# A change to a kernel

A Trainium2 kernel in raw Bass. Each change is traced through the code before it is run; then its result is given, and at the end why.

## The inputs

From the reference program:

~~~python
kernel_name = 'mk_hybrid_d1_jaxref_r4_33d7ad'
~~~

The reference program's inputs, by name, type and shape:

~~~text
L0_attn_a_x: float32 [8, 1024, 256]
L0_attn_a_wq: float32 [256, 256]
L0_attn_a_bq: float32 [256]
L0_attn_a_wk: float32 [256, 256]
L0_attn_a_bk: float32 [256]
L0_attn_a_wv: float32 [256, 256]
L0_attn_a_bv: float32 [256]
L0_attn_a_wo: float32 [256, 256]
L0_attn_a_bo: float32 [256]
L0_attn_a_w3d: float32 [3, 256]
L0_attn_a_b3d: float32 [3]
L0_attn_b_Wkqv: float32 [16, 256, 48]
L0_attn_b_bkqv: float32 [16, 48]
L0_ffn_W_r: float32 [256, 256]
L0_ffn_W_k: float32 [256, 256]
L0_ffn_W_v: float32 [256, 256]
L0_ffn_mu_r: float32 [256]
L0_ffn_mu_k: float32 [256]
~~~

## The kernel

This version passes the check below. Parts that the changes do not touch are left out, as marked.

~~~python
from contextlib import ExitStack
import concourse.bass as bass
from concourse import mybir
F32 = mybir.dt.float32
BF16 = mybir.dt.bfloat16
ALU = mybir.AluOpType
ACT = mybir.ActivationFunctionType
AX = mybir.AxisListType
P = 128
B, S, C = 8, 1024, 256
H, HD = 16, 16
NT = S // P
NC = C // P
HALF = S // 2
TPH = HALF // P
GH = 4
NG = H // GH
H8 = P // HD
NHT = H // H8
EPS = 1e-5
SCALE = HD ** -0.5
TINY = 1e-18
LOWEST = -3.0e38
VC = C + 4
POS, ONE = C, C + 3
VW = HD + 1
HI, MID, LO = 0, 1, 2
K_SLOTS = (HI, MID, LO, HI, MID, HI)
Q_SLOTS = (HI, HI, HI, MID, MID, LO)
KROWS = HD * len(K_SLOTS)
SROWS = KROWS + 2
MAX_BANKS, EXP_BANKS = 3, 2
STACKS = 3
N_STACK_DMA = 9
KEY_PIECES = [(kt, P * kt, HALF) for kt in range(TPH)] + \
             [(kt, max(HALF, P * kt), S) for kt in range(NT)]
DIAGONAL = [q0 == P * kt for kt, q0, _ in KEY_PIECES]
NTH_DIAGONAL = [sum(DIAGONAL[:m]) for m in range(len(KEY_PIECES))]
QUERY_PIECES = [(i, 0, P * (i + 1)) for i in range(TPH)] + \
               [(i, 0, HALF) for i in range(TPH, NT)] + \
               [(i, HALF, P * (i + 1)) for i in range(TPH, NT)]
NP = len(KEY_PIECES)
assert NP == len(QUERY_PIECES) == 12
NS = NG * NP
LEAD = NP + 2
PIECES = B * NS
SLOTS = PIECES + LEAD + 4
GROUPS = B * NG
X_BUFFERS = 3
XO = 16
QUARTERS = 4 * SLOTS
TURN = 4 * NS
ATT1, FFN2, FFN4, PROJ3 = -44, 50, 82, 114
FIRST = {("att1", 0): -220, ("ffn2", 0): -126, ("proj3", 0): -74,
         ("att1", 1): -28, ("ffn2", 1): 66, ("proj3", 1): 114}
OUTPUT_AT = [4 * (LEAD + TPH + 1) + 1, 4 * (LEAD + NP + 1) + 1]
LN_HALF = {"att1": 8, "ffn2": 16, "ffn4": 16, "proj3": 12}
STAGES = []
for n in range(B + 2):
    if n < B:
        STAGES += [(FIRST.get((s, n), TURN * (n - 1) + at), s, n, 0)
                   for s, at in (("att1", ATT1), ("ffn2", FFN2), ("proj3", PROJ3))]
    if 2 <= n <= B:
        STAGES += [(TURN * (n - 1) + FFN4, "ffn4", n - 2, 0)]
STAGES += [(start + LN_HALF[s], s, n, 1) for start, s, n, _ in STAGES]
STAGES += [(OUTPUT_AT[h] + 4 * NP * (GROUPS - 1) + 10, "ffn4", B - 1, h) for h in range(2)]
STAGES.sort()
LN_AT = {stage[1:]: q for q, stage in enumerate(STAGES)}
FFN_AT = {key: f for f, key in enumerate([stage[1:] for stage in STAGES if stage[1] in ("ffn2", "ffn4")])}
def halves_before(stage, n, h):
    return sum(1 for item in STAGES[:LN_AT[stage, n, h]] if item[1] in ("ffn2", "ffn4"))
PIECE_TIME = [2 + (q1 - q0) // P for _, q0, q1 in KEY_PIECES] + [5, 5, 5]
PIECE_AT = [34 + sum(PIECE_TIME[:p]) for p in range(NP + 4)]
def attended_from(t):
    return t + 2 if t < TPH else TPH + t + 2
JOBS = {"ln": [("tr", c, 12 + c, 1, 1, 2) for c in range(NC)],
        "att1": [("values1", t, 16 + t + TPH * (t // TPH), 1, 1, 2) for t in range(NT)] +
                [("positions", k, 29 + k, 1, 1, 1) for k in range(6)] +
                [("attend", t, PIECE_AT[attended_from(t)] + 2, t // 2 + 1, 1, 2) for t in range(NT)],
        "ffn": [("keys", j, 24 + 2 * j, 2, 1, 1) for j in range(2)] +
               [("receptance", j, 31 + 2 * j, 2, 1, 1) for j in range(2)] +
               [("products", j, 36 + 2 * j, 2, 1, 2) for j in range(2)],
        "proj3": [("project", j, 24 + 3 * j, 2, 1, 1) for j in range(8)] +
                 [("values3", j, 26 + 6 * j, 2, 3, 2) for j in range(4)]}
def stage_jobs(s, n, h):
    jobs = [((name, s, n, h, k), *when) for name, k, *when in JOBS["ln"]]
    body = "ffn" if s in ("ffn2", "ffn4") else s
    if body == "ffn" or h == 0:
        jobs += [((name, s, n, h, k), *when) for name, k, *when in JOBS[body]]
    return jobs
def place():
    parts, delay = [], {}
    for start, s, n, h in STAGES:
        for key, first, count, step, after in stage_jobs(s, n, h):
            delay[key] = after
            parts += [(start + first + step * k, key, k, k == count - 1) for k in range(count)]
    parts.sort(key=lambda part: part[0])
    rows = [(4 * NP * (g + 1) + 1, ("maxima", g)) for g in range(GROUPS)]
    rows += [(OUTPUT_AT[h] + 4 * NP * g + 5, ("output", g, h)) for g in range(GROUPS) for h in range(2)]
    rows.sort()
    quarters, bank, emptied, late = {}, {}, {}, []
    free, before, shift, u = [BEGIN, BEGIN], BEGIN, 0, BEGIN
    while parts or rows:
        while rows and rows[0][0] <= u and min(free) <= u:
            key = rows.pop(0)[1]
            k = free.index(min(free))
            quarters[key], bank[key], emptied[key] = [u], k, u + 2
            free[k] = u + 2
        if parts:
            at, key, k, last = parts[0]
            regained = max(0, shift - max(0, at - before) // 4)
            if at + regained <= u and (k > 0 or min(free) <= u):
                parts.pop(0)
                before, shift = at, max(regained, u - at)
                late.append((at, shift))
                if k == 0:
                    bank[key] = free.index(min(free))
                    free[bank[key]] = NEVER
                    quarters[key] = []
                quarters[key].append(u)
                if last:
                    emptied[key] = free[bank[key]] = u + delay[key]
        u += 1
    return quarters, bank, emptied, late
NEVER = 10 ** 6
BEGIN = STAGES[0][0]
PARTS_AT, BANK, EMPTIED_AT, LATE = place()
BANK[0,], BANK[1,] = 0, 1
END = max(EMPTIED_AT.values()) + 20
WRITTEN_AT = {}
# ... lines 131 to 133 left out
def clock(start):
    return lambda k: WRITTEN_AT[start + k]
P1_AT = [sum(S - P * j for j in range(kt)) for kt in range(NT)]
P1_COLS = sum(S - P * j for j in range(NT))
def bass_hybrid(nc, x, wq, bq, wk, bk, wv, bv, wo, bo, w3d, b3d, wkqv, bkqv, w_r, w_k, w_v,
                mu_r, mu_k, out):
    parts_dram = nc.dram_tensor("parts_dram", [B, 2, NHT, 3, HD, H8, S], BF16, kind="Internal").ap()
    nc.disable_value_cache = True
    with ExitStack() as ctx:
        def sb(name, shape, dt=F32):
            return ctx.enter_context(nc.sbuf_tensor(name, shape, dt))
        def psum(name):
            return ctx.enter_context(nc.psum_tensor(name, [P, HALF], F32))
        def sem(name):
            return ctx.enter_context(nc.semaphore(name))
# ... lines 149 to 164 left out
        BV, MUR, MUK, BKQ = 0, 2, 4, 6
        xs = [sb(f"xs{k}", [P, NT, C]) for k in range(X_BUFFERS)]
        xh = sb("xh", [P, TPH, C])
        xt = sb("xt", [P, NC, XO + S])
        st = sb("st", [P, 2, TPH, 6])
        mv = sb("mv", [P, 2, TPH, 2])
        var_eps = sb("var_eps", [P, 2, TPH])
        rstd = sb("rstd", [P, 2, TPH])
        minus_half = sb("minus_half", [P, TPH])
        vp = sb("vp", [P, NT, VC])
# ... lines 175 to 185 left out
        v3 = [sb(f"v3{k}", [P, NT, H, VW]) for k in range(2)]
        ks = [sb(f"ks{r}", [SROWS, GH, S], BF16) for r in range(STACKS)]
        qs = [sb(f"qs{r}", [SROWS, GH, S], BF16) for r in range(STACKS)]
        piece_max = sb("piece_max", [P, GH, NP])
        neg_max = sb("neg_max", [P, 2, GH, NT], BF16)
# ... lines 191 to 209 left out
        setup_full, setup_taken = sem("setup_full"), sem("setup_taken")
        x_loaded = [[sem(f"x_loaded{k}{h}") for h in range(2)] for k in range(X_BUFFERS)]
        out_stored = [sem(f"out_stored{h}") for h in range(2)]
        ln_step, rstd_ready, xh_ready, tr_full, xt_ready = (
            sem(n) for n in ("ln_step", "rstd_ready", "xh_ready", "tr_full", "xt_ready"))
        v1_full, vp_ready, neg_ready, pb_full, pb_ready = (
            sem(n) for n in ("v1_full", "vp_ready", "neg_ready", "pb_full", "pb_ready"))
        sq_ready, sum_ready, dist2_ready, log_done, dist_done, p1_exp, p1_sel, pv1_full, rinv_done, x1_done = (
            sem(n) for n in ("sq_ready", "sum_ready", "dist2_ready", "log_done", "dist_done", "p1_exp", "p1_sel",
                             "pv1_full", "rinv_done", "x1_done"))
        (diff_done, xr_ready, xk_ready, k_full, r_full, kr_ready, ka_ready, rexp_done, rlog_done,
         th_ready, v_full, tm_ready, x_added) = (
            sem(n) for n in (
                "diff_done", "xr_ready", "xk_ready", "k_full", "r_full", "kr_ready", "ka_ready",
                "rexp_done", "rlog_done", "th_ready", "v_full", "tm_ready", "x_added"))
        kq_full, x32_ready, hi_done, rest_done, mid_done, lo_done, v3_full, v3_ready = (
            sem(n) for n in ("kq_full", "x32_ready", "hi_done", "rest_done", "mid_done", "lo_done",
                             "v3_full", "v3_ready"))
        part_stored = [sem(f"part_stored{k}") for k in range(2)]
        stack_ready = [sem(f"stack_ready{r}") for r in range(STACKS)]
        max_full, max_free, c_step, negmax_ready, negmaxT_full, negmaxT_ready, crow_ready = (
            sem(n) for n in ("max_full", "max_free", "c_step", "negmax_ready", "negmaxT_full",
                             "negmaxT_ready", "crow_ready"))
        s_full, exp_done, sel_done, pv_done, ot_ready, on_full, rsum_done, on_ready, xb_added = (
            sem(n) for n in ("s_full", "exp_done", "sel_done", "pv_done", "ot_ready",
                             "on_full", "rsum_done", "on_ready", "xb_added"))
        o_full = [sem(f"o_full{h}") for h in range(2)]
        third_ready = sem("third_ready")
        rows_of_ones = sem("rows_of_ones")
        stats_seen, p1_seen, exp_seen, scores_seen = (
            sem(name) for name in ("stats_seen", "p1_seen", "exp_seen", "scores_seen"))
        x_tok = x.rearrange("b (t p) c -> b p t c", p=P)
        out_tok = out.rearrange("b (t p) c -> b p t c", p=P)
        def dve_statistics(at, s, n, h):
            dve, q = nc.vector, LN_AT[s, n, h]
            r, src = q % 2, xs[n % X_BUFFERS]
            base = 3 * q
            for t in range(TPH):
                yield at(t)
                if s == "att1":
                    if t == 0:
                        dve.wait_ge(x_loaded[n % X_BUFFERS][h], 16 * (n // X_BUFFERS + 1))
                elif s == "ffn2":
                    dve.wait_ge(x1_done, 8 * n + TPH * h + t + 1)
                elif s == "proj3":
                    dve.wait_ge(x_added, 2 * FFN_AT["ffn2", n, h] + t // 2 + 1)
                elif t == 0:
                    dve.wait_ge(xb_added, 8 * n + 2 * (NG - 1) + h + 1)
                last = dve.bn_stats(st[:, r, t, :], src[:, TPH * h + t, :])
            last.then_inc(ln_step, 1)
            yield at(TPH)
            if q >= 2:
                dve.wait_ge(xh_ready, TPH * (q - 1))
            dve.wait_ge(ln_step, base + 1).then_inc(stats_seen, 1)
            for t in range(TPH):
                last = dve.bn_aggr(mv[:, r, t, :], st[:, r, t, :])
            last.then_inc(ln_step, 1)
            dve.wait_ge(ln_step, base + 2)
            dve.tensor_scalar(var_eps[:, r, :], mv[:, r, :, 1], EPS, None, ALU.add).then_inc(ln_step, 1)
        def pool_normalise(at, s, n, h):
            pool, q = nc.gpsimd, LN_AT[s, n, h]
            r, src = q % 2, xs[n % X_BUFFERS]
            yield at(6)
            pool.wait_ge(ln_step, 3 * q + 3)
            pool.tensor_tensor(rstd[:, r, :], var_eps[:, r, :], minus_half[:, :], ALU.pow).then_inc(rstd_ready, 1)
            pool.wait_ge(rstd_ready, q + 1)
            if q > 0:
                pool.wait_ge(tr_full, 2 * q)
            for t in range(TPH):
                yield at(7 + t)
                pool.tensor_scalar(xh[:, t, :], src[:, TPH * h + t, :], mv[:, r, t, 0:1], rstd[:, r, t:t + 1],
                                   ALU.subtract, ALU.mult).then_inc(xh_ready, 1)
        def act_transposed(at, s, n, h):
            act, q = nc.scalar, LN_AT[s, n, h]
            for c in range(NC):
                yield EMPTIED_AT["tr", s, n, h, c]
                act.wait_ge(tr_full, 2 * q + c + 1)
                if c == 0:
                    if s == "att1":
                        act.wait_ge(v3_full, 4 * n)
                    else:
                        act.wait_ge(v1_full, 8 * (n + 1 if s == "ffn2" else min(n + 3, B)) if s != "proj3" else 0)
                    if halves_before(s, n, h):
                        act.wait_ge(xr_ready, halves_before(s, n, h))
                act.activation(xt[:, c, XO + HALF * h:XO + HALF * (h + 1)],
                               side_of("tr", s, n, h, c)[:, :],
                               ACT.Copy).then_inc(xt_ready, 1)
        def pe_transposed(s, n, h):
            q = LN_AT[s, n, h]
            for c in range(NC):
                yield PARTS_AT["tr", s, n, h, c][0]
                nc.tensor.wait_ge(xh_ready, TPH * (q + 1))
                bank = side_job(("tr", s, n, h, c), xt_ready, 2 * q + c + 1)
                for t in range(TPH):
                    mm = nc.tensor.transpose(bank[:, P * t:P * (t + 1)], xh[:, t, P * c:P * (c + 1)],
                                             ident[:, :])
                mm.then_inc(tr_full, 1)
        def dve_att1(at, n):
            dve = nc.vector
            def values(t):
                dve.wait_ge(v1_full, 8 * n + t + 1)
                dve.tensor_tensor(vp[:, t, 0:C + 3], side_of("values1", "att1", n, 0, t)[:, 0:C + 3], bias_vp[:, :],
                                  ALU.add).then_inc(vp_ready, 1)
            def negate(h):
                dve.wait_ge(vp_ready, 8 * n + TPH * (h + 1))
                if n > 0:
                    dve.wait_ge(p1_exp, NP * n)
                dve.tensor_scalar(neg_pos[:, TPH * h:TPH * (h + 1), :],
                                  vp[:, TPH * h:TPH * (h + 1), POS:POS + 3], -1.0, None,
                                  ALU.mult).then_inc(neg_ready, 1)
            def distance(p):
                kt, q0, q1 = KEY_PIECES[p]
                w = q1 - q0
                dve.wait_ge(sum_ready, NP * n + p + 1)
                dve.wait_ge(third_ready, NP * n + p + 1)
                dve.scalar_tensor_tensor(out=sq[:, p % 2, 0, 0:w], in0=sq[:, p % 2, 0, 0:w],
                                         scalar=TINY, in1=sq[:, p % 2, 2, 0:w],
                                         op0=ALU.max, op1=ALU.add).then_inc(dist2_ready, 1)
            def residual(t):
                bank = side_of("attend", "att1", n, 0, t)
                dve.wait_ge(pv1_full, 8 * n + t + 1)
                dve.reciprocal(rinv1[:, t:t + 1], bank[:, ONE:ONE + 1]).then_inc(rinv_done, 1)
                dve.wait_ge(rinv_done, 8 * n + t + 1)
                res = xs[n % X_BUFFERS][:, t, :]
                dve.scalar_tensor_tensor(out=res, in0=bank[:, 0:C], scalar=rinv1[:, t:t + 1], in1=res,
                                         op0=ALU.mult, op1=ALU.add).then_inc(x1_done, 1)
            for t in range(NT):
                yield EMPTIED_AT["values1", "att1", n, 0, t]
# ... lines 338 to 349 left out
        def act_att1(at, n):
            act = nc.scalar
            def positions(c, h):
                k = 3 * h + c
                act.wait_ge(pb_full, 6 * n + k + 1)
                act.activation(pb[:, c, HALF * h:HALF * (h + 1)], side_of("positions", "att1", n, 0, k)[:, :],
                               ACT.Copy).then_inc(pb_ready, 1)
            def square(p, c):
                kt, q0, q1 = KEY_PIECES[p]
                w = q1 - q0
                if c == 0:
                    act.wait_ge(neg_ready, 2 * n + kt // TPH + 1)
                    act.wait_ge(pb_ready, 6 * n + (3 if q1 <= HALF else 6))
                    act.wait_ge(p1_exp, NP * n + max(0, p - 1))
                    if p == 0 and halves_before("att1", n, 0):
                        act.wait_ge(tm_ready, 2 * halves_before("att1", n, 0))
                mm = act.activation(sq[:, p % 2, c, 0:w], pb[:, c, q0:q1], ACT.Square,
# ... lines 367 to 371 left out
            def transform(p, k):
# ... lines 373 to 379 left out
                elif k == 1:
                    act.wait_ge(log_done, NP * n + p + 1)
                    act.activation(d, d, ACT.Exp, scale=0.5).then_inc(dist_done, 1)
                else:
                    if p == 0:
                        act.wait_ge(pv1_full, 8 * n)
# ... lines 386 to 398 left out
        def pool_att1(at, n):
            pool = nc.gpsimd
            def select(p):
                kt, q0, _ = KEY_PIECES[p]
                block = p1[:, P1_AT[kt]:P1_AT[kt] + P]
                pool.wait_ge(p1_exp, NP * n + p + 1).then_inc(p1_seen, 1)
                pool.affine_select(out=block, in_=block, compare_op=ALU.is_ge, fill=0.0, base=0,
                                   pattern=[[1, P]], channel_multiplier=-1).then_inc(p1_sel, 1)
            for p in range(NP + 2):
                if p >= 2 and DIAGONAL[p - 2]:
                    yield at(PIECE_AT[p])
                    select(p - 2)
# ... lines 411 to 416 left out
        def pe_att1(n):
            pe = nc.tensor
            def values(t):
                if t % TPH == 0:
                    pe.wait_ge(xt_ready, 2 * LN_AT["att1", n, t // TPH] + 2)
                bank = side_job(("values1", "att1", n, 0, t), vp_ready, 8 * n + t + 1)
                for c in range(NC):
                    mm = pe.matmul(bank[:, 0:C + 3], xt[:, c, XO + P * t:XO + P * (t + 1)], wvp[:, c, :],
                                   start=(c == 0), stop=(c == NC - 1))
                mm.then_inc(v1_full, 1)
            def positions(c, h):
                pe.wait_ge(vp_ready, 8 * n + TPH * (h + 1))
                bank = side_job(("positions", "att1", n, 0, 3 * h + c), pb_ready, 6 * n + 3 * h + c + 1)
                for t in range(TPH):
                    mm = pe.transpose(bank[:, P * t:P * (t + 1)],
                                      vp[:, TPH * h + t, POS + c:POS + c + 1].to_broadcast([P, P]),
                                      ident[:, :])
                mm.then_inc(pb_full, 1)
# ... lines 435 to 440 left out
            for t in range(NT):
                yield PARTS_AT["attend", "att1", n, 0, t][0]
                m = t + 1 if t < TPH else TPH + t + 1
                pe.wait_ge(p1_exp, NP * n + m)
                pe.wait_ge(p1_sel, NT * n + t + 1)
# ... lines 446 to 452 left out
        def pool_ffn(at, s, n, h):
            pool, f, src = nc.gpsimd, FFN_AT[s, n, h], xs[n % X_BUFFERS]
            for c in range(NC):
                yield at(17 + c)
# ... lines 457 to 462 left out
                pool.tensor_tensor(xr[:, c, :], xt[:, c, XO + HALF * h:XO + HALF * (h + 1)],
                                   xt[:, c, XO - 1 + HALF * h:XO - 1 + HALF * (h + 1)],
                                   ALU.subtract).then_inc(diff_done, 1)
            for j in range(2):
                yield at(28 + 2 * j)
                pool.wait_ge(kr_ready, 2 * f + j + 1)
                if f > 0:
                    pool.wait_ge(v_full, 2 * f)
                pool.tensor_tensor(ka[:, j, :], kr[:, j, :], kr[:, j, :], ALU.mult).then_inc(ka_ready, 1)
            for j in range(2):
                yield at(41 + 2 * j)
                pool.wait_ge(tm_ready, 2 * f + j + 1)
                pair = src[:, TPH * h + 2 * j:TPH * h + 2 * j + 2, :]
                pool.tensor_tensor(pair, pair, tm[:, 2 * j:2 * j + 2, :], ALU.add).then_inc(x_added, 1)
        def dve_ffn(at, s, n, h):
            dve, f = nc.vector, FFN_AT[s, n, h]
            before = xt[:, :, XO - 1 + HALF * h:XO - 1 + HALF * h + HALF]
            for c in range(NC):
# ... lines 481 to 484 left out
                last = dve.scalar_tensor_tensor(
                    out=xk[:, c, :], in0=xr[:, c, :], scalar=cols[:, MUK + c:MUK + c + 1],
                    in1=before[:, c, :], op0=ALU.mult, op1=ALU.add)
            last.then_inc(xk_ready, 1)
            dve.wait_ge(xk_ready, f + 1)
            for c in range(NC):
                yield at(23 + 2 * c)
                last = dve.scalar_tensor_tensor(
                    out=xr[:, c, :], in0=xr[:, c, :], scalar=cols[:, MUR + c:MUR + c + 1],
                    in1=before[:, c, :], op0=ALU.mult, op1=ALU.add)
            last.then_inc(xr_ready, 1)
            for j in range(2):
# ... lines 497 to 501 left out
                dve.tensor_tensor(tm[:, 2 * j:2 * j + 2, :], th[:, 2 * j:2 * j + 2, :],
                                  side_of("products", s, n, h, j)[:, :].rearrange("p (t c) -> p t c", c=C),
                                  ALU.mult).then_inc(tm_ready, 1)
        def act_ffn(at, s, n, h):
            act, f = nc.scalar, FFN_AT[s, n, h]
            def relu_k(j):
                act.wait_ge(k_full, 2 * f + j + 1)
                if f > 0:
                    act.wait_ge(ka_ready, 2 * f - 1 + j)
                act.activation(kr[:, j, :], side_of("keys", s, n, h, j)[:, :], ACT.Relu).then_inc(kr_ready, 1)
            def sigmoid(j, k):
# ... lines 513 to 520 left out
                elif k == 1:
                    act.wait_ge(rexp_done, job)
                    act.activation(r, r, ACT.Ln, bias=1.0).then_inc(rlog_done, 1)
                else:
                    act.wait_ge(rlog_done, job)
                    act.activation(r, r, ACT.Exp, scale=-1.0).then_inc(th_ready, 1)
# ... lines 527 to 543 left out
                mm.then_inc(k_full, 1)
            for name, lhs, rhs, full, taken, ready, value in (
                    ("receptance", xr, wrT, r_full, rexp_done, xr_ready, f + 1),
                    ("products", ka, wvT, v_full, tm_ready, ka_ready, 2 * f + 2)):
                for j in range(2):
                    job = name, s, n, h, j
                    yield PARTS_AT[job][0]
                    pe.wait_ge(ready, value)
                    bank = side_job(job, taken, 2 * f + j + 1)
                    for t in range(2):
                        yield PARTS_AT[job][t]
                        for c in range(NC):
                            mm = pe.matmul(bank[:, C * t:C * (t + 1)],
                                           lhs[:, c, P * (2 * j + t):P * (2 * j + t + 1)], rhs[:, c, :],
                                           start=(c == 0), stop=(c == NC - 1))
                    mm.then_inc(full, 1)
        def dve_proj3(at, n):
            dve = nc.vector
            for j in range(8):
                r = j % 2
                yield at(24 + 3 * j + 3)
                dve.wait_ge(part_stored[r], 64 * n + 16 * (j // 2))
                dve.wait_ge(x32_ready, 8 * n + j + 1)
                dve.tensor_copy(parts[:, r, HI, :], x32[:, r, :]).then_inc(hi_done, 1)
                yield at(24 + 3 * j + 4)
                dve.wait_ge(hi_done, 8 * n + j + 1)
                dve.tensor_tensor(x32[:, r, :], x32[:, r, :], parts[:, r, HI, :],
                                  ALU.subtract).then_inc(rest_done, 1)
                yield at(24 + 3 * j + 5)
                dve.wait_ge(rest_done, 8 * n + j + 1)
                dve.tensor_copy(parts[:, r, MID, :], x32[:, r, :]).then_inc(mid_done, 1)
        def act_proj3(at, n):
            act = nc.scalar
            for j in range(8):
                yield EMPTIED_AT["project", "proj3", n, 0, j]
                kq, ht = (j // NHT) % 2, j % NHT
                act.wait_ge(kq_full, 8 * n + j + 1)
                act.wait_ge(lo_done, 8 * n + max(j - 1, 0))
                act.activation(x32[:, j % 2, :], side_of("project", "proj3", n, 0, j)[:, :], ACT.Identity,
                               bias=cols[:, BKQ + 2 * kq + ht:BKQ + 2 * kq + ht + 1]).then_inc(x32_ready, 1)
        def pool_proj3(at, n):
            for j in range(8):
                yield at(24 + 3 * j + 6)
                nc.gpsimd.wait_ge(mid_done, 8 * n + j + 1)
                nc.gpsimd.tensor_tensor(parts[:, j % 2, LO, :], x32[:, j % 2, :], parts[:, j % 2, MID, :],
                                        ALU.subtract).then_inc(lo_done, 1)
        def sp_proj3(at, n):
            for j in range(8):
                yield at(24 + 3 * j + 7)
                h, kq, ht = j // 4, (j // NHT) % 2, j % NHT
                nc.sync.wait_ge(lo_done, 8 * n + j + 1)
                nc.sync.dma_start(
                    parts_dram[n, kq, ht].rearrange("r d h n -> (d h) r n")[:, :, HALF * h:HALF * (h + 1)],
                    parts[:, j % 2, :, :]).then_inc(part_stored[j % 2], 16)
        def pe_proj3(n):
            pe = nc.tensor
            for j in range(8):
                h, kq, ht = j // 4, (j // NHT) % 2, j % NHT
                job = "project", "proj3", n, 0, j
                yield PARTS_AT[job][0]
                pe.wait_ge(xt_ready, 2 * LN_AT["proj3", n, h] + 2)
                bank = side_job(job, x32_ready, 8 * n + j + 1)
                for c in range(NC):
                    yield PARTS_AT[job][c]
                    mm = pe.matmul(bank[:, :], wkq[:, c, kq, ht, :, :],
                                   xt[:, c, XO + HALF * h:XO + HALF * (h + 1)],
                                   start=(c == 0), stop=(c == NC - 1))
                mm.then_inc(kq_full, 1)
        def pe_values3(n):
            for j in range(4):
                job = "values3", "proj3", n, 0, j
                yield PARTS_AT[job][0]
                bank = side_job(job, v3_ready, 4 * n + j + 1)
                for t in range(2):
                    yield PARTS_AT[job][t]
                    at = P * (2 * j + t)
                    for c in range(NC):
                        mm = nc.tensor.matmul(bank[:, C * t:C * (t + 1)], xt[:, c, XO + at:XO + at + P],
                                              wv3[:, c, :, :], start=(c == 0), stop=(c == NC - 1))
                mm.then_inc(v3_full, 1)
        def dve_values3(at, n):
            for j in range(4):
                yield EMPTIED_AT["values3", "proj3", n, 0, j]
                if j == 0 and n >= 2:
                    nc.vector.wait_ge(pv_done, NS * (n - 1))
                nc.vector.wait_ge(v3_full, 4 * n + j + 1)
                for t in range(2):
                    last = nc.vector.tensor_tensor(
                        v3[n % 2][:, 2 * j + t, :, 0:HD],
                        side_of("values3", "proj3", n, 0, j)[:, C * t:C * (t + 1)].rearrange("p (h d) -> p h d", d=HD),
                        bv3[:, :, :], ALU.add)
                last.then_inc(v3_ready, 1)
        def sp_load(n, h):
            if n >= X_BUFFERS:
                nc.sync.wait_ge(out_stored[h], 16 * (n - X_BUFFERS + 1))
            nc.sync.dma_start(xs[n % X_BUFFERS][:, TPH * h:TPH * (h + 1), :],
                              x_tok[n][:, TPH * h:TPH * (h + 1), :]).then_inc(x_loaded[n % X_BUFFERS][h], 16)
        def sp_store(n, h):
            nc.sync.wait_ge(x_added, 2 * FFN_AT["ffn4", n, h] + 2)
            nc.sync.dma_start(out_tok[n][:, TPH * h:TPH * (h + 1), :],
                              xs[n % X_BUFFERS][:, TPH * h:TPH * (h + 1), :]).then_inc(out_stored[h], 16)
        def sp_stack(group):
            n, g = divmod(group, NG)
            r = group % STACKS
            ht, h0 = g // 2, GH * (g % 2)
            if group >= STACKS:
                nc.sync.wait_ge(s_full, GH * NP * (group - STACKS + 1))
            for k in range(2):
                nc.sync.wait_ge(part_stored[k], 64 * n + 64)
            src = parts_dram[n]
            def copy(to, kq, slot, part, count):
                nc.sync.dma_start(
                    to[HD * slot:HD * (slot + count), :, :],
                    src[kq, ht, part:part + count].rearrange("r d h n -> (r d) h n")[:, h0:h0 + GH, :]
                ).then_inc(stack_ready[r], 16)
            copy(ks[r], 0, 0, HI, 3)
            copy(ks[r], 0, 3, HI, 2)
            copy(ks[r], 0, 5, HI, 1)
            for slot, part in enumerate(Q_SLOTS):
                copy(qs[r], 1, slot, part, 1)
        emptied = [None, None]
        def side_of(*job):
            return side[BANK[job]]
        def side_job(job, taken, value):
            k = BANK[job]
            if emptied[k] is not None:
                nc.tensor.wait_ge(*emptied[k])
            emptied[k] = (taken, value)
            return side[k]
        def pe_att3(u):
            pe = nc.tensor
            t, j = divmod(u, GH)
            e = t - LEAD
            if 0 <= t < PIECES:
                g, m = divmod(t, NP)
                if m == 0 and j == 0:
                    pe.wait_ge(stack_ready[g % STACKS], 16 * N_STACK_DMA * (g // STACKS + 1))
                tile, k0, k1 = QUERY_PIECES[m]
                r = g % STACKS
                if u >= MAX_BANKS:
                    pe.wait_ge(max_free, u + 1 - MAX_BANKS)
                pe.matmul(max_bank[u % MAX_BANKS][:, 0:k1 - k0], qs[r][0:KROWS, j, P * tile:P * (tile + 1)],
                          ks[r][0:KROWS, j, k0:k1], start=True, stop=True).then_inc(max_full, 1)
            if 0 <= e < PIECES:
                g, m = divmod(e, NP)
                if m == 0 and j == 0:
                    pe.wait_ge(crow_ready, 32 * (g + 1))
                kt, q0, q1 = KEY_PIECES[m]
                r = g % STACKS
                k = GH * e + j
                if k >= EXP_BANKS:
                    pe.wait_ge(exp_done, k + 1 - EXP_BANKS)
                pe.matmul(exp_bank[k % EXP_BANKS][:, 0:q1 - q0], ks[r][:, j, P * kt:P * (kt + 1)],
                          qs[r][:, j, q0:q1], start=True, stop=True).then_inc(s_full, 1)
            if j == GH - 1 and 1 <= e <= PIECES:
                g, m = divmod(e - 1, NP)
                n = g // NG
                kt, q0, q1 = KEY_PIECES[m]
                h = 0 if m < TPH else 1
                if g % NG == 0 and m == 0:
                    pe.wait_ge(v3_ready, 4 * n + 4)
                pe.wait_ge(exp_done, GH * e)
# ... lines 706 to 709 left out
                for j in range(GH):
                    mm = pe.matmul(o_bank[32 * j:32 * j + VW, q0 - HALF * h:q1 - HALF * h],
                                   v3[n % 2][:, kt, GH * (g % NG) + j, :], pt[:, (e - 1) % 2, j, 0:q1 - q0],
                                   start=(kt == 0), stop=(q1 - q0 == P), skip_group_check=True)
                mm.then_inc(pv_done, 1)
        def act_att3(u):
            act = nc.scalar
            t, j = divmod(u, GH)
            e = t - LEAD
            if 0 <= e < PIECES:
                m = e % NP
                kt, q0, q1 = KEY_PIECES[m]
                if j == 0 and e > 1:
                    act.wait_ge(pv_done, e - 1)
                k = GH * e + j
                act.wait_ge(s_full, k + 1)
                act.activation(pt[:, e % 2, j, 0:q1 - q0], exp_bank[k % EXP_BANKS][:, 0:q1 - q0], ACT.Exp,
                               scale=SCALE).then_inc(exp_done, 1)
        def dve_att3(u):
            dve = nc.vector
            t, j = divmod(u, GH)
            if 0 <= t < PIECES:
                g, m = divmod(t, NP)
                tile, k0, k1 = QUERY_PIECES[m]
                w = k1 - k0
                if m == 0 and j == 0 and g > 0:
                    dve.wait_ge(negmax_ready, g)
                scores = max_bank[u % MAX_BANKS][:, 0:w]
                dve.wait_ge(max_full, u + 1).then_inc(scores_seen, 1)
                if k1 == P * (tile + 1):
                    dve.tensor_tensor_reduce(scores, scores, mask[:, HALF - w:HALF], 1.0, LOWEST, ALU.add, ALU.max,
                                             piece_max[:, j, m:m + 1]).then_inc(max_free, 1)
                else:
                    dve.tensor_reduce(piece_max[:, j, m:m + 1], scores, AX.X, ALU.max).then_inc(max_free, 1)
                if m == NP - 1 and j == GH - 1:
                    dve.wait_ge(max_free, u + 1)
                    dve.tensor_tensor(piece_max[:, :, TPH:NT], piece_max[:, :, TPH:NT],
                                      piece_max[:, :, NT:NP], ALU.max).then_inc(c_step, 1)
                    dve.wait_ge(c_step, 2 * g + 1)
                    dve.tensor_scalar(neg_max[:, 0, :, :], piece_max[:, :, 0:NT], -1.0, None,
                                      ALU.mult).then_inc(c_step, 1)
                    dve.wait_ge(c_step, 2 * g + 2)
                    dve.scalar_tensor_tensor(out=neg_max[:, 1, :, :], in0=piece_max[:, :, 0:NT],
                                             scalar=-1.0, in1=neg_max[:, 0, :, :], op0=ALU.mult,
                                             op1=ALU.subtract).then_inc(negmax_ready, 1)
        def pool_att3(u):
            pool = nc.gpsimd
            t, j = divmod(u, GH)
            e = t - LEAD - 1
            if j == 0 and 0 <= e < PIECES and DIAGONAL[e % NP]:
                block = pt[:, e % 2, :, 0:P]
                pool.wait_ge(exp_done, GH * (e + 1)).then_inc(exp_seen, 1)
                pool.affine_select(out=block, in_=block, compare_op=ALU.is_ge, fill=0.0, base=0,
                                   pattern=[[0, GH], [1, P]], channel_multiplier=-1).then_inc(sel_done, 1)
        def sp_att3(u):
            t, j = divmod(u, GH)
            if u == -4:
                for g in range(STACKS):
                    sp_stack(g)
            if j == 0 and (t + 4) % NP == 0 and STACKS <= (t + 4) // NP < GROUPS:
                sp_stack((t + 4) // NP)
            n, late = divmod(t - NS, NS)
            if j == 0 and late == 35 and 0 <= n < B - 2:
                for h in range(2):
                    sp_store(n, h)
                for h in range(2):
                    if n + X_BUFFERS < B:
                        sp_load(n + X_BUFFERS, h)
        def pe_maxima(g):
            yield PARTS_AT["maxima", g][0]
            nc.tensor.wait_ge(negmax_ready, g + 1)
            bank = side_job(("maxima", g), negmaxT_ready, g + 1)[:, :].bitcast(BF16)
            for c in range(2):
                mm = nc.tensor.transpose(bank[0:GH * NT, P * c:P * (c + 1)],
                                         neg_max[:, c, :, :].rearrange("p j t -> p (j t)"), identb[:, :])
            mm.then_inc(negmaxT_full, 1)
        def dve_maxima(g):
            yield EMPTIED_AT["maxima", g]
            nc.vector.wait_ge(negmaxT_full, g + 1)
            if g > 0:
                nc.vector.wait_ge(crow_ready, 32 * g)
            bank = side_of("maxima", g)[:, :].bitcast(BF16)
            nc.vector.tensor_copy(neg_maxT[:, :, :],
                                  bank[0:GH * NT, 0:2 * P].rearrange("p (c n) -> p c n", c=2)
                                  ).then_inc(negmaxT_ready, 1)
        def sp_maxima(g):
            yield EMPTIED_AT["maxima", g] + 1
            r = g % STACKS
            nc.sync.wait_ge(negmaxT_ready, g + 1)
            for c in range(2):
                nc.sync.dma_start(qs[r][KROWS + c:KROWS + c + 1, :, :], neg_maxT[:, c, :]
                                  ).then_inc(crow_ready, 16)
        def act_output(g, h):
            yield OUTPUT_AT[h] + 4 * NP * g
            nc.scalar.wait_ge(pv_done, NP * g + (TPH if h == 0 else NP))
            if 2 * g + h > 1:
                nc.scalar.wait_ge(on_full, 2 * g + h - 1)
            nc.scalar.activation(ot[:, h, :], o_bank[:, :], ACT.Copy).then_inc(ot_ready, 1)
        def pe_output(g, h):
            yield PARTS_AT["output", g, h][0]
            nc.tensor.wait_ge(ot_ready, 2 * g + h + 1)
            bank = side_job(("output", g, h), on_ready, 2 * g + h + 1)
            for q in range(TPH):
                mm = nc.tensor.transpose(bank[:, P * q:P * (q + 1)], ot[:, h, P * q:P * (q + 1)], ident[:, :])
            mm.then_inc(on_full, 1)
        def dve_output(g, h):
            yield EMPTIED_AT["output", g, h]
            dve, k = nc.vector, 2 * g + h
            dve.wait_ge(on_full, k + 1)
            o = side_of("output", g, h)[:, :].rearrange("p (t j d) -> p t j d", t=TPH, j=GH)
            if k > 0:
                dve.wait_ge(on_ready, k)
            dve.reciprocal(rsum[:, :, :], o[:, :, :, HD]).then_inc(rsum_done, 1)
            dve.wait_ge(rsum_done, k + 1)
            if k > 0:
                dve.wait_ge(xb_added, k)
            dve.tensor_tensor(on[:, :, :, :], o[:, :, :, 0:HD],
                              rsum[:, :, :].unsqueeze(3).to_broadcast([P, TPH, GH, HD]),
                              ALU.mult).then_inc(on_ready, 1)
        def pool_output(g, h):
            yield EMPTIED_AT["output", g, h] + 2
            n, c0 = g // NG, GH * HD * (g % NG)
            nc.gpsimd.wait_ge(on_ready, 2 * g + h + 1)
            nc.gpsimd.wait_ge(x_added, 2 * FFN_AT["ffn2", n, h] + 2)
            x_half = xs[n % X_BUFFERS][:, TPH * h:TPH * (h + 1), c0:c0 + GH * HD]
            nc.gpsimd.tensor_tensor(x_half, x_half, on[:, :, :, :].rearrange("p t j d -> p t (j d)"),
                                    ALU.add).then_inc(xb_added, 1)
        def schedule(attention, maxima, output, stage):
            parts = [maxima(g) for g in range(GROUPS) if maxima]
            parts += [output(g, h) for g in range(GROUPS) for h in range(2) if output]
            parts += [part for start, s, n, h in STAGES for part in stage(clock(start), s, n, h)]
            parts = [[next(part), part] for part in parts]
            for u in range(BEGIN, END):
                attention(u)
                for entry in parts:
                    while entry[0] <= u:
                        entry[0] = next(entry[1], NEVER)
                parts = [entry for entry in parts if entry[0] < NEVER]
            assert not parts
        block = ctx.enter_context(nc.Block())
        @block.sync
        def _(sp):
# ... lines 852 to 864 left out
            sp.dma_start(bv3[:, :, :], bkqv[:, 2 * HD:3 * HD].unsqueeze(0).to_broadcast([P, H, HD])
                         ).then_inc(rows_loaded, 16)
            for n in range(X_BUFFERS):
                for h in range(2):
                    sp_load(n, h)
            schedule(sp_att3, sp_maxima, None, lambda at, s, n, h: [sp_proj3(at, n)] if s == "proj3" and h == 0 else [])
            for n in range(B - 2, B):
                for h in range(2):
# ... lines 873 to 876 left out
        def _(pool):
# ... lines 878 to 891 left out
            pool.wait_ge(consts_ready, 8)
            for r in range(STACKS):
                pool.memset(ks[r][KROWS:SROWS, :, :], 1.0).then_inc(rows_of_ones, 1)
            def stage(at, s, n, h):
                body = {"att1": [pool_att1(at, n)], "proj3": [pool_proj3(at, n)]}.get(s, []) if h == 0 else []
                return [pool_normalise(at, s, n, h)] + ([pool_ffn(at, s, n, h)] if s in ("ffn2", "ffn4") else body)
            pool.wait_ge(rows_of_ones, STACKS)
            pool.wait_ge(weights_ready, 1)
            schedule(pool_att3, None, pool_output, stage)
        @block.scalar
        def _(act):
            def stage(at, s, n, h):
                body = {"att1": [act_att1(at, n)], "proj3": [act_proj3(at, n)]}.get(s, []) if h == 0 else []
                return [act_transposed(at, s, n, h)] + ([act_ffn(at, s, n, h)] if s in ("ffn2", "ffn4") else body)
            act.preload_act_table_set("natural_log_exp_and_others")
            act.wait_ge(weights_ready, 1)
            schedule(act_att3, None, act_output, stage)
        @block.vector
        def _(dve):
# ... lines 911 to 936 left out
            for a in range(NC):
                dve.tensor_scalar(bv_wide[:, a, :], bv_wide[:, a, :], cols[:, BV + a:BV + a + 1], None,
                                  ALU.mult).then_inc(bv_spread, 1)
            dve.wait_ge(setup_full, job + 1)
            dve.tensor_copy(wvp[:, :, C:C + 3],
# ... lines 942 to 954 left out
            def stage(at, s, n, h):
                body = {"att1": [dve_att1(at, n)], "proj3": [dve_proj3(at, n), dve_values3(at, n)]}.get(s, []) if h == 0 else []
                return [dve_statistics(at, s, n, h)] + ([dve_ffn(at, s, n, h)] if s in ("ffn2", "ffn4") else body)
            schedule(dve_att3, dve_maxima, dve_output, stage)
        @block.tensor
        def _(pe):
# ... lines 961 to 965 left out
            def setup_job():
                jobs[0] += 1
                return side_job(((jobs[0] - 1) % 2,), setup_taken, jobs[0])
# ... lines 969 to 996 left out
            pe.wait_ge(consts_ready, 8)
            pe.wait_ge(rows_of_ones, STACKS)
            def stage(at, s, n, h):
                body = {"att1": [pe_att1(n)], "proj3": [pe_proj3(n), pe_values3(n)]}.get(s, []) if h == 0 else []
                return [pe_transposed(s, n, h)] + ([pe_ffn(s, n, h)] if s in ("ffn2", "ffn4") else body)
            schedule(pe_att3, pe_maxima, pe_output, stage)
_INS = ['L0_attn_a_x', 'L0_attn_a_wq', 'L0_attn_a_bq', 'L0_attn_a_wk', 'L0_attn_a_bk', 'L0_attn_a_wv',
# ... lines 1004 to 1006 left out
_OUTS = [((B, S, C), 'float32')]
def kernel(**inputs):
# ... lines 1009 to 1014 left out
    for name in _INS:
        a = _np.ascontiguousarray(inputs[name])
        arrays[f"in_{name}_dram"] = a
        args.append(nc.dram_tensor(f"in_{name}_dram", a.shape, _mybir.dt.from_np(a.dtype), kind="ExternalInput").ap())
    for i, (shape, dtype) in enumerate(_OUTS):
        dt = _mybir.dt.from_np(_np.dtype(dtype))
        args.append(nc.dram_tensor(f"out_{i}_dram", shape, dt, kind="ExternalOutput").ap())
# ... lines 1022 to 1025 left out
~~~

## The check

Each version is built for the chip and then run in the instruction-level simulator with its race detector on. The run must end, and the outputs must be finite and agree with the reference within bounds. A version can fail by a data race, a semaphore race, a deadlock, NaN or inf, wrong values, a read of memory that it has not written, or a refusal by the build. The simulator fills memory that was never written with NaN and refuses most reads of bytes that still belong to an earlier tile.

## Change 1, to the kernel above

~~~diff
--- before.py
+++ after.py
@@ -73,7 +73,7 @@
 PIECE_AT = [34 + sum(PIECE_TIME[:p]) for p in range(NP + 4)]
 def attended_from(t):
     return t + 2 if t < TPH else TPH + t + 2
-JOBS = {"ln": [("tr", c, 12 + c, 1, 1, 2) for c in range(NC)],
+JOBS = {"ln": [("tr", c, 13 + c, 1, 1, 2) for c in range(NC)],
         "att1": [("values1", t, 16 + t + TPH * (t // TPH), 1, 1, 2) for t in range(NT)] +
                 [("positions", k, 29 + k, 1, 1, 1) for k in range(6)] +
                 [("attend", t, PIECE_AT[attended_from(t)] + 2, t // 2 + 1, 1, 2) for t in range(NT)],
@@ -266,19 +266,20 @@
             last.then_inc(ln_step, 1)
             dve.wait_ge(ln_step, base + 2)
             dve.tensor_scalar(var_eps[:, r, :], mv[:, r, :, 1], EPS, None, ALU.add).then_inc(ln_step, 1)
+            for t in range(TPH):
+                yield at((8, 10, 11, 12)[t])
+                if t == 0:
+                    dve.wait_ge(rstd_ready, q + 1)
+                    if q > 0:
+                        dve.wait_ge(tr_full, 2 * q)
+                dve.tensor_scalar(xh[:, t, :], src[:, TPH * h + t, :], mv[:, r, t, 0:1], rstd[:, r, t:t + 1],
+                                  ALU.subtract, ALU.mult).then_inc(xh_ready, 1)
         def pool_normalise(at, s, n, h):
             pool, q = nc.gpsimd, LN_AT[s, n, h]
-            r, src = q % 2, xs[n % X_BUFFERS]
+            r = q % 2
             yield at(6)
             pool.wait_ge(ln_step, 3 * q + 3)
             pool.tensor_tensor(rstd[:, r, :], var_eps[:, r, :], minus_half[:, :], ALU.pow).then_inc(rstd_ready, 1)
-            pool.wait_ge(rstd_ready, q + 1)
-            if q > 0:
-                pool.wait_ge(tr_full, 2 * q)
-            for t in range(TPH):
-                yield at(7 + t)
-                pool.tensor_scalar(xh[:, t, :], src[:, TPH * h + t, :], mv[:, r, t, 0:1], rstd[:, r, t:t + 1],
-                                   ALU.subtract, ALU.mult).then_inc(xh_ready, 1)
         def act_transposed(at, s, n, h):
             act, q = nc.scalar, LN_AT[s, n, h]
             for c in range(NC):
~~~

### Trace

1. The diff, hunk by hunk.
- `JOBS["ln"]`: both "tr" jobs move from quarters 12, 13 to 13, 14 of their stage. `place()` then recomputes PARTS_AT, BANK, EMPTIED_AT and LATE for the two side PSUM banks.
- `dve_statistics`: four VectorE `tensor_scalar` at +8, +10, +11, +12 write `xh`, read xs, `mv`, `rstd`, wait on `rstd_ready` and `tr_full`, and increment `xh_ready`.
- `pool_normalise`: loses those four writes and its two waits, and keeps the `pow` into `rstd`. `src` goes from it.

2. Operands. `dve.tensor_scalar(xh[:, t, :], src[...], mv[:, r, t, 0:1], rstd[:, r, t:t + 1], ALU.subtract, ALU.mult)` has one SBUF tensor input and two [P, 1] scalars. Per the Trainium skill's VectorE page, two such scalars must share a dtype; both tiles come from `sb` with F32. All start at partition 0. `src` is still defined at the top of `dve_statistics`. The form is legal.

3. Is `mv` complete when VectorE reads it as a scalar? The VectorE page warns that a same-engine read after write can be stale without a semaphore. Between `bn_aggr` and the new reads stands `dve.wait_ge(ln_step, base + 2)`, and `base + 2` is the increment on the last `bn_aggr`. Closed.

4. Is `rstd` complete? Pool writes it after `ln_step` 3q+3 and increments `rstd_ready`; VectorE waits for q+1 at t == 0. For q=0 the value is 1, for q=1 it is 2. Pool alone increments it, in stage order. The other three t follow on the same queue.

5. Reuse of the r slots. Stage q=2 writes `mv[:, 0]` after `xh_ready >= TPH * 1 = 4`, so stage 0's four reads have completed. Pool's `pow` of stage 2 waits for `ln_step` 9, which comes from an instruction issued after that wait, so `rstd[:, 0]` is no longer being read. `var_eps[:, 0]` was read by the stage 0 `pow`, and `xh_ready` 4 lies behind `rstd_ready` 1. The same argument holds for any q, as only q-2 shares the slot.

6. `xh` is one buffer. Stage q writes t=0 after `tr_full >= 2 * q`: q=1 needs 2, both transposes of stage 0. PE waits for `xh_ready >= TPH * (q + 1)`, i.e. 4 for q=0, before it reads. Only VectorE increments `xh_ready` now, in stage order: a stage's last write is at +12 and the next stage's first at +8 of a start at least 8 later, i.e. +16 or more. Counts and writers agree.

7. xs. Pool used to read xs in its own order, and Pool also writes xs in `x_added` and `xb_added`. Does a Pool write now race with VectorE's read?
- For ffn stages the write waits for `tm_ready`, whose product multiplies a PE result. That is reached through `ka_ready`, `kr_ready`, `k_full`, then `xk_ready` and `xt` (the connecting waits are partly in omitted lines of pool_ffn, dve_ffn and pe_ffn); ACT writes `xt` after `tr_full`, which lies behind `xh_ready`.
- For proj3, `pool_output` waits for `on_ready`, behind the attention, behind `sp_stack`, which waits for `part_stored` 64n+64 on both semaphores. That covers all eight projections, each behind `xt_ready` of its half.
- Residual writes are on VectorE, behind `pv1_full`.

On the read side, the statistics' waits (`x_loaded`, `x1_done`, `x_added`, `xb_added`) stand earlier on the same VectorE queue. No unordered pair remains in view.

8. Deadlock, VectorE upon Pool. VectorE at +8 waits for Pool at +6, which needs VectorE at +4. Could an earlier Pool item need VectorE after +8? `pool_output` is at EMPTIED+2 against `dve_output` at EMPTIED; `pool_proj3` at +6 of its slot against `mid_done` at +5; `x_added` at 41+2j against products placed from 36+2j. Each consumer sits after its producer, so no printed edge points back. The body of `clock`'s table is left out (lines 131 to 133), so only its use as an increasing time is relied on.

9. Deadlock, VectorE upon PE. The tightest pair is att1, with half starts 8 apart. In a middle turn h0 starts at 148 and its transposes are at 161, 162; h1's first normalise is at 156+8 = 164. So `tr_full` is issued first. h0's last normalise is at 160, before 161. In `place()` a shift shrinks by at most a quarter of the gap, so this order is kept. PE's bank waits use EMPTIED times no later than the transpose's own quarter, hence before VectorE's wait.

10. VectorE waiting on itself: `xh_ready >= TPH * (q - 1)` at +4 of stage q needs stage q-2's +12 issued. Starts per turn are -44, -36, 50, 66, 82, 98, 114, 126; the smallest distance over two stages is 28 (98 to 126), and 4+28 exceeds 12. The first turn (-220, -212, -126, -110, -74, -62, -28, -20) and the end (1426, 1442, 1575, 1607) are wider.

11. The later transposes against their consumers. tr at 13, 14 are emptied at 15, 16. `values1` t=0 is at 16, so PE at 16 waits for ACT at 16. ACT's copy there needs `tr_full` from quarter 14, and its attention part needs `s_full` that PE issues in `attention(u)` ahead of its parts. This tie resolves. For t=4: h1's copy is at 8+16 = 24 and `values1` at 16+4+4 = 24, the same tie. `diff` is at 17+c and keys at 24, later than the copy.

12. Can `place()` itself loop for ever? A "tr" needs a bank, and none is free if project and values3 both hold one between their parts. Relative to proj3 that is after project's k=0 at 27, 33, 39, 45 (the sort puts "tr" after "project"). The new tr times there are 25, 26 (proj3 h1), and 47, 48 (the next att1, 34 later). At n=1 they are 59, 60. None equals 27, 33, 39 or 45. At 47, "tr" sorts ahead of values3's last part, while only values3 holds a bank; `tr` takes the other and values3 follows. ACT's wait for `v3_full` 4n comes two quarters after that tr. Elsewhere, ffn2 h1's tr at 29, 30 of h0 falls between keys (24 to 27) and receptance (31), and attend ends at 60 before ffn2's tr at 63.

13. Removed Pool waits. `rstd_ready` guarded only Pool's own read. `tr_full` 2q guarded `xh`, which Pool no longer writes. Some Pool waits are in omitted lines of pool_ffn and pool_att1; no printed Pool access is left needing the removed ones.

14. Weighing. Values are computed by the same formula on fp32 data. The riskiest new access is VectorE's write of `xh` together with its read of Pool's `rstd`; it is closed by `dve.wait_ge(rstd_ready, q + 1)` and `dve.wait_ge(tr_full, 2 * q)`. The residual risk is a cycle from shifted placement, for which no edge was found. The forecast is a pass.

Verdict before the run: it passes the check (chance of passing: 85 in 100).

### Result

The version deadlocked.

~~~text
DeadlockException: Deadlock detected!
simulate(): machine quiescent with 10 timeline(s) still parked — deadlock:
  Core 0: SP waits for an instruction of its own.
  Core 0: SP is stuck at I-244 (DMACopy, kernel.py:656): part_stored1 (Sem159) is 176 and must be >= 192. SP I-254 (DMACopy, kernel.py:596) would add 16, but comes 9 instructions after this wait, on the same engine; 20 more instructions would add to it.
  Core 0: PL is stuck at I-1241 (TensorTensor, kernel.py:416): sq_ready (Sem127) is 36 and must be >= 37. ACT I-4162 (Activation, kernel.py:367) would add 1, but comes 8 instructions after I-4148, where ACT is stuck; 59 more instructions would add to it.
  Core 0: DVE is stuck at I-10698 (EventSemaphore, just before kernel.py:741): max_full (Sem163) is 384 and must be >= 385. PE I-18758 (Matmult, kernel.py:686) would add 1, but comes 1 instruction after I-18757, where PE is stuck; 1151 more instructions would add to it.
  Core 0: PE is stuck at I-18757 (EventSemaphore, just before kernel.py:686): stack_ready2 (Sem162) is 288 and must be >= 432. SP I-244 (DMACopy, kernel.py:656) would add 16, but SP is stuck at it; 71 more instructions would
~~~

## Trying a fix

SP's line: group 8 (image 2) waits at u = 368 for part_stored1 >= 64*2+64 = 192; it is 176, since the store of j = 7 comes later on SP itself. PE then lacks stack_ready2 432; that line is cut. DVE lacks PE's max_full.

The store stands at 306+52 = 358, so ten quarters of lateness put it at or behind 368, where `schedule` calls attention first. Recounting `place()` from 266 with no lateness gives 10 after the "tr" part at 353; with `12 + c` it gives 7, hence 365. Lines 131 to 133 are left out, so the mapping is likely that shift.

`13 + c` is the fault. A repair must restore the bank timetable and finish `xh` before 12. Moving the stack's issue would leave the lateness.

~~~diff
--- before.py
+++ after.py
@@ -74,5 +74,5 @@
 def attended_from(t):
     return t + 2 if t < TPH else TPH + t + 2
-JOBS = {"ln": [("tr", c, 13 + c, 1, 1, 2) for c in range(NC)],
+JOBS = {"ln": [("tr", c, 12 + c, 1, 1, 2) for c in range(NC)],
         "att1": [("values1", t, 16 + t + TPH * (t // TPH), 1, 1, 2) for t in range(NT)] +
                 [("positions", k, 29 + k, 1, 1, 1) for k in range(6)] +
@@ -268,5 +268,5 @@
             dve.tensor_scalar(var_eps[:, r, :], mv[:, r, :, 1], EPS, None, ALU.add).then_inc(ln_step, 1)
             for t in range(TPH):
-                yield at((8, 10, 11, 12)[t])
+                yield at(8 + t)
                 if t == 0:
                     dve.wait_ge(rstd_ready, q + 1)
~~~

`place()` returns to the passing kernel's timetable, so image 2's last store should precede its stack on SP. VectorE writes `xh` at 8 to 11, before PE's transpose at 12 and after Pool's `pow` at 6. The next half's first write is at 16 or later, behind the transposes at 12 and 13. Waits and counts stay the same. The remaining risk is a cycle through left-out VectorE or Pool lines that the early deadlock hid; a pass is likely. Chance of passing: 88 in 100.

The patched version passed the check.

The pass, not repeated on a chip, confirms that 12 + c with the writes at 8 to 11 removes the deadlock; neither hunk ran alone. The shifts 10 and 7 rest on no lateness at 266, and 365 also on left-out lines. "A repair must restore the bank timetable" is false: issuing the stack behind the j = 7 store would also put this wait behind its increment. The patch cures this order, gives up the later transposes, and leaves `sp_att3`'s fixed quarter to mend.

## Why change 1 failed

On an in-order queue a wait has to stand behind any increment it needs from that same queue. The rule comes from the code and the message. In the passing kernel only the 10 quarters between the store's nominal 358 and the stack's fixed 368 protected these lines.

A chip would hang too: the Trainium skill's DMA page says that a DMA's semaphore wait happens on the issuing sequencer.

The trace in hindsight. Step 8 holds for the Pool items that it names but does not hold for the whole kernel: "Each consumer sits after its producer, so no printed edge points back." It compared only items timed by `clock` or by the placement and never set `sp_stack`, issued from `sp_att3` at a raw quarter, against `sp_proj3`'s stores. Step 7 did quote the `part_stored` 64n+64 wait, but only as an ordering aid.

Step 9 kept order among shifted parts and did not ask what a shift does to work that is not shifted. Step 12 tested nominal quarters for a bank stall and never followed `shift` to its users. It also misread a tie: `parts.sort` compares the time alone and keeps the order of the stages, so at 47 the last part of values3, from the earlier stage, sorts ahead of "tr"; no bank stall follows from that. Step 14 named "a cycle from shifted placement" without pursuing it; its "no edge was found" missed the printed wait of `sp_stack`, and its forecast of a pass was wrong.

The printed code gives 358 against 368 for n = 2 (166 against 176 for n = 1) and `attention(u)` first. That left 9 quarters of tolerable lateness, which should have been checked by stepping `place()`, whose inputs are all printed. `place()` reads no time of the VectorE writes, so the slack, and not those writes, was the point to measure.

To carry over. When a change moves entries of a computed placement, compare every instruction issued at a fixed time with the shifted instructions on the same in-order queue that it waits for, directly or through other queues, and measure the slack against the new shift.
